# Reordering the tail of the attention pipeline: the last batch's denominator broadcasts, value products, probability splits and pair finishing

A Trainium2 kernel in raw Bass, reviewed for correctness before it was run.

## The reference

~~~python
import numpy as np
import jax
import jax.numpy as jnp
def _softmax(x, axis=-1):
    return jax.nn.softmax(x, axis=axis)
def _gelu(x):
    return jax.nn.gelu(x, approximate=True)
def _silu(x):
    return jax.nn.silu(x)
def _sigmoid(x):
    return jax.nn.sigmoid(x)
def _layernorm(x, axis=-1, eps=1e-05):
    m = jnp.mean(x, axis=axis, keepdims=True)
    v = jnp.var(x, axis=axis, keepdims=True)
    return (x - m) / jnp.sqrt(v + eps)
def _scatter_add(tgt, idx, src, axis=0):
    return tgt.at[idx].add(src)
def _segment_sum(src, seg, n):
    return jax.ops.segment_sum(src, seg, n)
kernel_name = 'mk_conv_seq_d1_conv_nchw256_r2_2ba782'
def setup_inputs(seed: int=0):
    np.random.seed(seed)
    _w = jnp.asarray
    def _rec_inputs():
        import jax
        import jax.numpy as jnp
        _gk = jax.random.key(seed)
        x = -0.0002928 + 1 * jax.random.normal(jax.random.fold_in(_gk, 1), (4, 128, 32, 32), jnp.float32)
        return x
    x = _rec_inputs()
    def _L0_conv_setup():
        import jax, jax.numpy as jnp
        import numpy as np
        GN_GROUPS = 8
        GN_EPS = 1e-05
        def _group_norm(x, w, b):
            B, C, H, W = x.shape
            g = x.reshape(B, GN_GROUPS, C // GN_GROUPS, H * W)
            mean = g.mean(axis=(2, 3), keepdims=True)
            var = g.var(axis=(2, 3), keepdims=True)
            g = (g - mean) * jax.lax.rsqrt(var + GN_EPS)
            h = g.reshape(B, C, H * W)
            return h * w[None, :, None] + b[None, :, None]
        key = jax.random.key(seed)
        ks = jax.random.split(key, 11)
        B, C, H, W = (4, 128, 32, 32)
        s = 1.0 / np.sqrt(C)
        inp = {'x': jax.random.normal(ks[0], (B, C, H, W), dtype=jnp.float32), 'gn_w': jnp.ones((C,), jnp.float32), 'gn_b': jnp.zeros((C,), jnp.float32), 'qw': jax.random.normal(ks[1], (C, C), jnp.float32) * s, 'qb': jnp.zeros((C,), jnp.float32), 'kw': jax.random.normal(ks[2], (C, C), jnp.float32) * s, 'kb': jnp.zeros((C,), jnp.float32), 'vw': jax.random.normal(ks[3], (C, C), jnp.float32) * s, 'vb': jnp.zeros((C,), jnp.float32), 'pw': jax.random.normal(ks[4], (C, C), jnp.float32) * s, 'pb': jnp.zeros((C,), jnp.float32)}
        return inp
    _L0_conv_all = _L0_conv_setup()
    _L0_conv_in = {k: v for k, v in _L0_conv_all.items() if k in ('gn_w', 'gn_b', 'qw', 'qb', 'kw', 'kb', 'vw', 'vb', 'pw', 'pb')}
    del _L0_conv_all
    return {'x': x, 'L0_conv_gn_w': _L0_conv_in['gn_w'], 'L0_conv_gn_b': _L0_conv_in['gn_b'], 'L0_conv_qw': _L0_conv_in['qw'], 'L0_conv_qb': _L0_conv_in['qb'], 'L0_conv_kw': _L0_conv_in['kw'], 'L0_conv_kb': _L0_conv_in['kb'], 'L0_conv_vw': _L0_conv_in['vw'], 'L0_conv_vb': _L0_conv_in['vb'], 'L0_conv_pw': _L0_conv_in['pw'], 'L0_conv_pb': _L0_conv_in['pb']}
def reference(x, L0_conv_gn_w, L0_conv_gn_b, L0_conv_qw, L0_conv_qb, L0_conv_kw, L0_conv_kb, L0_conv_vw, L0_conv_vb, L0_conv_pw, L0_conv_pb):
    import jax
    import jax.numpy as jnp
    def _L0_conv_ref(x, gn_w, gn_b, qw, qb, kw, kb, vw, vb, pw, pb):
        import jax, jax.numpy as jnp
        import numpy as np
        GN_GROUPS = 8
        GN_EPS = 1e-05
        def _group_norm(x, w, b):
            B, C, H, W = x.shape
            g = x.reshape(B, GN_GROUPS, C // GN_GROUPS, H * W)
            mean = g.mean(axis=(2, 3), keepdims=True)
            var = g.var(axis=(2, 3), keepdims=True)
            g = (g - mean) * jax.lax.rsqrt(var + GN_EPS)
            h = g.reshape(B, C, H * W)
            return h * w[None, :, None] + b[None, :, None]
        B, C, H, W = x.shape
        h = _group_norm(x, gn_w, gn_b)
        q = jnp.einsum('oc,bcn->bon', qw, h) + qb[None, :, None]
        k = jnp.einsum('oc,bcn->bon', kw, h) + kb[None, :, None]
        v = jnp.einsum('oc,bcn->bon', vw, h) + vb[None, :, None]
        attn = jnp.einsum('bcn,bcm->bnm', q, k) / jnp.sqrt(jnp.asarray(C, x.dtype))
        attn = jax.nn.softmax(attn, axis=-1)
        out = jnp.einsum('bnm,bcm->bcn', attn, v)
        out = jnp.einsum('oc,bcn->bon', pw, out) + pb[None, :, None]
        return x + out.reshape(B, C, H, W)
    def _gn(v, G=32, eps=1e-05):
        B_, C_, H_, W_ = v.shape
        g = v.reshape(B_, G, C_ // G, H_, W_)
        m = jnp.mean(g, axis=(2, 3, 4), keepdims=True)
        s = jnp.var(g, axis=(2, 3, 4), keepdims=True)
        return ((g - m) / jnp.sqrt(s + eps)).reshape(v.shape)
    def _ln_c(v, eps=1e-06):
        m = jnp.mean(v, axis=1, keepdims=True)
        s = jnp.var(v, axis=1, keepdims=True)
        return (v - m) / jnp.sqrt(s + eps)
    def _ln_t(v, eps=1e-05):
        m = jnp.mean(v, axis=-1, keepdims=True)
        s = jnp.var(v, axis=-1, keepdims=True)
        return (v - m) / jnp.sqrt(s + eps)
    def _to_tokens(v):
        B_, C_, H_, W_ = v.shape
        return v.reshape(B_, C_, H_ * W_).transpose(0, 2, 1)
    def _from_tokens(t, like):
        B_, C_, H_, W_ = like.shape
        return t.transpose(0, 2, 1).reshape(B_, C_, H_, W_)
    x = _L0_conv_ref(x, L0_conv_gn_w, L0_conv_gn_b, L0_conv_qw, L0_conv_qb, L0_conv_kw, L0_conv_kb, L0_conv_vw, L0_conv_vb, L0_conv_pw, L0_conv_pb)
    return x
_drawn_inputs = setup_inputs
def setup_inputs(seed=0):
    import zlib
    import numpy as np
    out = dict(_drawn_inputs(seed))
    spreads = {'L0_conv_gn_w': (1.0, 0.2),
     'L0_conv_gn_b': (0.0, 0.1),
     'L0_conv_qb': (0.0, 0.734),
     'L0_conv_kb': (0.0, 0.8),
     'L0_conv_vb': (0.0, 0.1),
     'L0_conv_pb': (0.0, 0.1)}
    factors = {}
    for name, (base, spread) in spreads.items():
        noise = np.random.default_rng([zlib.crc32(name.encode()), seed]).standard_normal(out[name].shape)
        drawn = base * np.exp(spread * noise) if base else spread * noise
        out[name] = jnp.asarray(drawn.astype(out[name].dtype))
    for name, factor in factors.items():
        out[name] = (out[name] * factor).astype(out[name].dtype)
    return out
~~~

## The kernel before

This version passed the check below.

~~~python
from contextlib import ExitStack
import concourse.bass as bass
from concourse import mybir
from concourse.alu_op_type import AluOpType as ALU
F32 = mybir.dt.float32
F32R = mybir.dt.float32r
ACT = mybir.ActivationFunctionType
AX = mybir.AxisListType
P = 128
Q = 32
NQ = P // Q
GROUPS = 8
EPS = 1e-5
BANK = 512
LAG = 12
AHEAD = 2
V_STEP = LAG - 9
RING = 3
TAIL_SPLIT = (1, 1, 2, 1, 1, 1, 1)
TAIL_MULTIPLIED = (1, 2, 1, 2, 2)
def build(nc, x, vectors, weights, out):
    B, C, N = x.shape
    CH = N // P
    KT = CH
    CQ = CH * Q
    HALVES = N // BANK
    PT = KT // 2
    GC = BANK // P
    VP = 2
    VT = KT // VP
    SCALE = float(C) ** -0.5
    CPG = C // GROUPS
    STEPS = B * CH
    L = B - 1
    PAIRS = CH // 2
    PN = 2 * P
    DIRECT = CH * L
    assert B > 2 and B % 2 == 0 and C == P and HALVES == 2 and 2 * NQ == CH and 2 * CQ == BANK and CQ * PT == N
    with ExitStack() as ctx:
        def sb(name, shape, dt=F32):
            return ctx.enter_context(nc.sbuf_tensor(name, shape, dt))
        def psum(name, shape):
            return ctx.enter_context(nc.psum_tensor(name, shape, F32))
        def sem(name):
            return ctx.enter_context(nc.semaphore(name))
        x_sb = sb("x_sb", [P, B, N])
        w_in = sb("w_in", [P, 4, P])
        QW, KW, PW, VW = range(4)
        cols = sb("cols", [P, 6])
        GNW, GNB, QB, KB, VB, PB = range(6)
        qb_scaled = sb("qb_scaled", [P, 1])
        out_bias = sb("out_bias", [P, 1])
        ident = sb("ident", [P, P])
        group_mean = sb("group_mean", [P, P])
        minus_half = sb("minus_half", [P, 1])
        warm = sb("warm", [P, 1])
        wqk_hi = sb("wqk_hi", [P, 2, P], F32R)
        wqk_lo = sb("wqk_lo", [P, 2, P], F32R)
        wpv = sb("wpv", [P, P])
        bn = sb("bn", [P, HALVES, 6])
        chan = sb("chan", [P, 2])
        gmean = sb("gmean", [P, 1])
        dmean = sb("dmean", [P, 1])
        cvar = sb("cvar", [P, 1])
        gvar = sb("gvar", [P, 1])
        rstd = sb("rstd", [P, 1])
        gscale = sb("gscale", [P, 1])
        gms = sb("gms", [P, 1])
        gshift = sb("gshift", [P, 1])
        h = sb("h", [P, 2, N])
        h_hi = sb("h_hi", [P, N], F32R)
        h_lo = sb("h_lo", [P, N], F32R)
        qk_hi = sb("qk_hi", [P, 2, N], F32R)
        qk_lo = sb("qk_lo", [P, 2, N], F32R)
        v_hi = sb("v_hi", [P, 2, KT, P], F32R)
        v_lo = sb("v_lo", [P, 2, KT, P], F32R)
        negmax = sb("negmax", [P, CH])
        den = sb("den", [P, CH])
        rden = sb("rden", [P, 2, CH])
        probs = sb("probs", [P, 2, N])
        pT = sb("pT", [P, NQ, KT, CQ])
        p_hi = sb("p_hi", [P, RING, PT, CQ], F32R)
        p_lo = sb("p_lo", [P, RING, PT, CQ], F32R)
        rden_bc = sb("rden_bc", [P, N])
        normed = sb("normed", [P, 2, BANK])
        vL_hi, vL_lo = (v[:, :].rearrange("p (t c) -> p t c", t=KT) for v in (h_hi, h_lo))
        rdenL_bc = h[:, (L + 1) % 2, :]
        blocks = [sb("blocks0", [P, NQ, KT, CH, Q]), None]
        with nc.sbuf_tensor("blocks1", [P, NQ, KT, CH, Q], F32) as blocks1:
            blocks[1] = blocks1
        pair_hi = sb("pair_hi", [P, 2, KT, 2, P], F32R)
        pair_lo = sb("pair_lo", [P, 2, KT, 2, P], F32R)
        S = psum("S", [P, 2, N])
        ACC = psum("ACC", [P, NQ, CQ])
        BC = psum("BC", [P, BANK])
        VT_PS = psum("VT_PS", [P, BANK])
        pair_out = [VT_PS[:, 0:PN], VT_PS[:, PN:2 * PN], VT_PS[:, 0:PN], ACC[:, 0, :]]
        x0_loaded = [sem(f"x0_loaded{f}") for f in range(HALVES)]
        xs_loaded, w_loaded, cols_loaded = map(sem, ("xs_loaded", "w_loaded", "cols_loaded"))
        ident_ready, gm_ready, half_ready = map(sem, ("ident_ready", "gm_ready", "half_ready"))
        qbs_ready, wqk_hi_ready, wqk_lo_ready = map(sem, ("qbs_ready", "wqk_hi_ready", "wqk_lo_ready"))
        pv_psum, wpv_ready, bias_ready = map(sem, ("pv_psum", "wpv_ready", "bias_ready"))
        bn_ready, chan_ready, gmean_psum, gmean_ready = map(sem, ("bn_ready", "chan_ready", "gmean_psum", "gmean_ready"))
        dmean_ready, cvar_ready, gvar_psum, gvar_ready = map(sem, ("dmean_ready", "cvar_ready", "gvar_psum", "gvar_ready"))
        rstd_ready, gscale_ready, gms_ready, gshift_ready = map(sem, ("rstd_ready", "gscale_ready", "gms_ready", "gshift_ready"))
        h_ready, h_hi_ready, h_lo_ready = map(sem, ("h_ready", "h_hi_ready", "h_lo_ready"))
        resid_ready = sem("resid_ready")
        k_psum, k_hi_ready, k_lo_ready = map(sem, ("k_psum", "k_hi_ready", "k_lo_ready"))
        q_psum, q_hi_ready, q_lo_ready = map(sem, ("q_psum", "q_hi_ready", "q_lo_ready"))
        v_psum, v_hi_ready, v_lo_ready = map(sem, ("v_psum", "v_hi_ready", "v_lo_ready"))
        scores_psum, negmax_ready, probs_ready, blocks_ready = map(sem, ("scores_psum", "negmax_ready", "probs_ready", "blocks_ready"))
        moved = [sem(f"moved{a}") for a in range(NQ)]
        MOVED = 16 * NQ
        p_hi_ready, p_lo_ready, part_done = map(sem, ("p_hi_ready", "p_lo_ready", "part_done"))
        rden_ready, bc_psum, bc_ready = map(sem, ("rden_ready", "bc_psum", "bc_ready"))
        pT_psum, pair_hi_ready, pair_lo_ready, pair_done = map(sem, ("pT_psum", "pair_hi_ready", "pair_lo_ready", "pair_done"))
        pair_normed, pair_out_ready = map(sem, ("pair_normed", "pair_out_ready"))
        normed_ready, out_ready, stored = map(sem, ("normed_ready", "out_ready", "stored"))
        def parts_of(c, lag, tail):
            t = c - CH * (L - 1) - lag
            if t < 0:
                return range(max(c - lag, 0), max(c - lag + 1, 0))
            first = CH * (L - 1) + sum(tail[:t])
            return range(first, first + sum(tail[t:t + 1]))
        def parts_split(c):
            return parts_of(c, LAG - AHEAD, TAIL_SPLIT)
        def parts_multiplied(c):
            return parts_of(c, LAG, TAIL_MULTIPLIED)
        block = ctx.enter_context(nc.Block())
        @block.sync
        def _(sp):
            for f in range(HALVES):
                cs = slice(BANK * f, BANK * (f + 1))
                sp.dma_start(x_sb[:, 0, cs], x[0, :, cs]).then_inc(x0_loaded[f], 16)
            sp.dma_start(cols[:, :], vectors).then_inc(cols_loaded, 16)
            sp.dma_start(w_in[:, :, :], weights.rearrange("n a b -> a n b")).then_inc(w_loaded, 16)
            sp.dma_start(x_sb[:, 1:B, :], x[1:B].rearrange("b c n -> c b n")).then_inc(xs_loaded, 16)
            for b in range(B):
                if b < L:
                    sp.wait_ge(blocks_ready, CH * (b + 1))
                    for a in range(NQ):
                        if b > 0:
                            sp.wait_ge(p_hi_ready, CH * (b - 1) + 2 * (a + 1))
                            sp.wait_ge(p_lo_ready, CH * (b - 1) + 2 * (a + 1))
                        for j in range(NQ):
                            sp.dma_start(pT[Q * j:Q * (j + 1), a].rearrange("p t n -> p (t n)"),
                                         blocks[b % 2][Q * a:Q * (a + 1), j].rearrange("p t c q -> p (t c q)"))\
                              .then_inc(moved[a], 16)
                if 0 < b < L:
                    sp.wait_ge(out_ready, 2 * b)
                    sp.dma_start(out[b - 1], x_sb[:, b - 1, :]).then_inc(stored, 16)
            sp.wait_ge(pair_out_ready, 2)
            sp.dma_start(out[L, :, 0:BANK], x_sb[:, L, 0:BANK]).then_inc(stored, 16)
            sp.wait_ge(out_ready, 2 * L)
            sp.dma_start(out[L - 1], x_sb[:, L - 1, :]).then_inc(stored, 16)
            for r in range(PAIRS // 2, PAIRS):
                sp.wait_ge(pair_out_ready, r + 1)
                cs = slice(PN * r, PN * (r + 1))
                sp.dma_start(out[L, :, cs], x_sb[:, L, cs]).then_inc(stored, 16)
            sp.wait_ge(stored, 16 * (B + PAIRS // 2))
        @block.tensor
        def _(pe):
            def group_means(b):
                pe.wait_ge(chan_ready, b + 1)
                pe.matmul(BC[:, 0:1], group_mean[:, :], chan[:, 0:1], start=True, stop=True).then_inc(gmean_psum, 1)
            def group_vars(b):
                pe.wait_ge(cvar_ready, b + 1)
                pe.matmul(BC[:, 2:3], group_mean[:, :], cvar[:, :], start=True, stop=True).then_inc(gvar_psum, 1)
            def project_k(b):
                if b > 0:
                    pe.wait_ge(probs_ready, CH * b - 1)
                for f in range(HALVES):
                    pe.wait_ge(h_hi_ready, HALVES * b + f + 1)
                    pe.wait_ge(h_lo_ready, HALVES * b + f + 1)
                    cs = slice(BANK * f, BANK * (f + 1))
                    pe.matmul(S[:, 0, cs], wqk_hi[:, 1, :], h_hi[:, cs], start=True, stop=False)
                    pe.matmul(S[:, 0, cs], wqk_lo[:, 1, :], h_hi[:, cs], start=False, stop=False)
                    pe.matmul(S[:, 0, cs], wqk_hi[:, 1, :], h_lo[:, cs], start=False, stop=True).then_inc(k_psum, 1)
            def project_q(b):
                if b > 0:
                    pe.wait_ge(probs_ready, CH * b)
                for f in range(HALVES):
                    cs = slice(BANK * f, BANK * (f + 1))
                    pe.matmul(S[:, 1, cs], wqk_lo[:, 0, :], h_hi[:, cs], start=True, stop=False)
                    pe.matmul(S[:, 1, cs], wqk_hi[:, 0, :], h_hi[:, cs], start=False, stop=False)
                    pe.matmul(S[:, 1, cs], wqk_hi[:, 0, :], h_lo[:, cs], start=False, stop=True).then_inc(q_psum, 1)
            def scores(c):
                b, i = c // CH, c % CH
                if i == 0:
                    pe.wait_ge(k_hi_ready, HALVES * (b + 1))
                    pe.wait_ge(k_lo_ready, HALVES * (b + 1))
                    pe.wait_ge(q_hi_ready, 2 * b + 1)
                    pe.wait_ge(q_lo_ready, 2 * b + 1)
                if i == 1:
                    pe.wait_ge(q_hi_ready, 2 * (b + 1))
                    pe.wait_ge(q_lo_ready, 2 * (b + 1))
                if c >= 2:
                    pe.wait_ge(probs_ready, c - 1)
                if c >= DIRECT + 2:
                    pe.wait_ge(pair_hi_ready, 2 * (c - 1 - DIRECT))
                    pe.wait_ge(pair_lo_ready, 2 * (c - 1 - DIRECT))
                qs = slice(P * i, P * (i + 1))
                for f in range(HALVES):
                    ks = slice(BANK * f, BANK * (f + 1))
                    pe.matmul(S[:, c % 2, ks], qk_hi[:, 0, qs], qk_hi[:, 1, ks], start=True, stop=False)
                    pe.matmul(S[:, c % 2, ks], qk_hi[:, 0, qs], qk_lo[:, 1, ks], start=False, stop=False)
                for f in range(HALVES):
                    ks = slice(BANK * f, BANK * (f + 1))
                    last = pe.matmul(S[:, c % 2, ks], qk_lo[:, 0, qs], qk_hi[:, 1, ks], start=False, stop=True)
                last.then_inc(scores_psum, 1)
            def value_part(m):
                b, n = m // CH, m % CH
                a, half = n // 2, n % 2
                if n == 0:
                    pe.wait_ge(v_hi_ready, VP * (b + 1))
                    pe.wait_ge(v_lo_ready, VP * (b + 1))
                if n % 4 == 0 and b > 0:
                    pe.wait_ge(normed_ready, 2 * (b - 1) + n // 4 + 1)
                pe.wait_ge(p_hi_ready, m + 1)
                pe.wait_ge(p_lo_ready, m + 1)
                for u in range(PT):
                    t = PT * half + u
                    pe.matmul(ACC[:, a, :], v_hi[:, b % 2, t, :], p_hi[:, m % RING, u, :], start=(t == 0), stop=False)
                    pe.matmul(ACC[:, a, :], v_hi[:, b % 2, t, :], p_lo[:, m % RING, u, :], start=False, stop=False)
                    last = pe.matmul(ACC[:, a, :], v_lo[:, b % 2, t, :], p_hi[:, m % RING, u, :],
                                     start=False, stop=(t == KT - 1))
                last.then_inc(part_done, 1)
            def broadcast_rden(k):
                b, g = k // 2, k % 2
                pe.wait_ge(rden_ready, k + 1)
                if k > 0:
                    pe.wait_ge(bc_ready, k)
                pe.wait_ge(gvar_ready, min(b + 3, B))
                for c in range(GC):
                    col = rden[:, b % 2, GC * g + c:GC * g + c + 1]
                    last = pe.transpose(BC[:, P * c:P * (c + 1)], col.to_broadcast([P, P]), ident[:, :])
                last.then_inc(bc_psum, 1)
            def transpose_probs(c):
                pe.wait_ge(probs_ready, c + 1)
                for t in range(KT):
                    last = pe.transpose(S[:, c % 2, P * t:P * (t + 1)], probs[:, c % 2, P * t:P * (t + 1)], ident[:, :])
                    if t % (KT // 2) == KT // 2 - 1:
                        last.then_inc(pT_psum, 1)
            def value_pair(r, half):
                if half == 0:
                    pe.wait_ge(v_hi_ready, VP * B)
                    pe.wait_ge(v_lo_ready, VP * B)
                    pe.wait_ge(pair_hi_ready, 4 * (r + 1))
                    pe.wait_ge(pair_lo_ready, 4 * (r + 1))
                    if r == 2:
                        pe.wait_ge(pair_normed, 2)
                    if r == 3:
                        pe.wait_ge(normed_ready, 2 * L - 1)
                for t in range(PT * half, PT * (half + 1)):
                    hi, lo = (p[:, r % 2, t].rearrange("p d q -> p (d q)") for p in (pair_hi, pair_lo))
                    pe.matmul(pair_out[r], vL_hi[:, t, :], hi, start=(t == 0), stop=False)
                    pe.matmul(pair_out[r], vL_hi[:, t, :], lo, start=False, stop=False)
                    last = pe.matmul(pair_out[r], vL_lo[:, t, :], hi, start=False, stop=(t == KT - 1))
                if half == 1:
                    last.then_inc(pair_done, 1)
            def value_tiles(b, p):
                if b + p > 0:
                    pe.wait_ge(v_hi_ready, VP * b + p)
                    pe.wait_ge(v_lo_ready, VP * b + p)
                for u in range(VT):
                    t = VT * p + u
                    last = pe.matmul(VT_PS[:, P * u:P * (u + 1)], h[:, b % 2, P * t:P * (t + 1)], wpv[:, :],
                                     start=True, stop=True)
                last.then_inc(v_psum, 1)
            pe.wait_ge(gm_ready, 3)
            group_means(0)
            group_vars(0)
            pe.wait_ge(w_loaded, 16)
            pe.wait_ge(gvar_ready, 1)
            pe.matmul(BC[:, 0:P], w_in[:, VW, :], w_in[:, PW, :], start=True, stop=True)
            pe.wait_ge(cols_loaded, 16)
            pe.matmul(BC[:, P:P + 1], w_in[:, PW, :], cols[:, VB:VB + 1], start=True, stop=True).then_inc(pv_psum, 1)
            pe.wait_ge(wqk_hi_ready, 2)
            pe.wait_ge(wqk_lo_ready, 2)
            project_k(0)
            project_q(0)
            pe.wait_ge(ident_ready, 1)
            for c in range(STEPS + 2):
                b, i = c // CH, c % CH
                if i == 0 and b < B:
                    for m in parts_multiplied(c):
                        value_part(m)
                if c < STEPS:
                    scores(c)
                if c > DIRECT and c <= STEPS:
                    transpose_probs(c - 1)
                if i != 0 or b == B:
                    for m in parts_multiplied(c):
                        value_part(m)
                if c >= DIRECT + 3:
                    value_pair((c - DIRECT - 3) // 2, (c - DIRECT - 3) % 2)
                if b < L and i == CH - 1:
                    project_k(b + 1)
                    project_q(b + 1)
                if 0 < b < B and i in (GC, GC + 1):
                    broadcast_rden(2 * (b - 1) + i - GC)
                if c == DIRECT + GC + 2 or c == STEPS:
                    broadcast_rden(2 * L + (c - DIRECT) // CH)
                if b < L and i == 2:
                    if b == 0:
                        pe.wait_ge(bias_ready, 1)
                        pe.wait_ge(wpv_ready, 1)
                    if b > 1:
                        pe.wait_ge(bc_ready, 2 * (b - 1))
                    group_means(b + 1)
                if b < L and i == 3:
                    group_vars(b + 1)
                if b < L and 0 <= i - V_STEP < VP:
                    if b == 0:
                        pe.wait_ge(wpv_ready, 1)
                    value_tiles(b, i - V_STEP)
                if b == L and i < VP:
                    value_tiles(L, i)
            value_pair(PAIRS - 1, 1)
        @block.scalar
        def _(act):
            def normalize_hi(b, f0, f1):
                act.wait_ge(gshift_ready, b + 1)
                if b > 0:
                    act.wait_ge(q_psum, HALVES * b)
                cs = slice(BANK * f0, BANK * f1)
                act.activation(h_hi[:, cs], x_sb[:, b, cs], ACT.Identity, bias=gshift[:, :], scale=gscale[:, :])\
                   .then_inc(h_hi_ready, f1 - f0)
            def add_k_bias(b):
                if b > 0:
                    act.wait_ge(scores_psum, CH * b)
                for f in range(HALVES):
                    act.wait_ge(k_psum, HALVES * b + f + 1)
                    cs = slice(BANK * f, BANK * (f + 1))
                    act.activation(qk_hi[:, 1, cs], S[:, 0, cs], ACT.Identity, bias=cols[:, KB:KB + 1])\
                       .then_inc(k_hi_ready, 1)
            def add_q_bias(b):
                for f in range(HALVES):
                    act.wait_ge(q_psum, 2 * b + f + 1)
                    cs = slice(BANK * f, BANK * (f + 1))
                    act.activation(qk_hi[:, 0, cs], S[:, 1, cs], ACT.Identity, bias=qb_scaled[:, :]).then_inc(q_hi_ready, 1)
            def exponentials(c):
                i = c % CH
                act.wait_ge(negmax_ready, c + 1)
                if c >= DIRECT + 2:
                    act.wait_ge(pT_psum, 2 * (c - 1 - DIRECT))
                elif c >= 2:
                    act.wait_ge(blocks_ready, c - 1)
                if c >= CH and i % GC == 0:
                    act.wait_ge(rden_ready, 2 * (c // CH - 1) + i // GC + 1)
                act.activation(probs[:, c % 2, :], S[:, c % 2, :], ACT.Exp, bias=negmax[:, i:i + 1],
                               accum_out=den[:, i:i + 1]).then_inc(probs_ready, 1)
            def split_probs(m):
                b, n = m // CH, m % CH
                a, half = n // 2, n % 2
                if half == 0:
                    act.wait_ge(moved[a], MOVED * (b + 1))
                if m >= RING:
                    act.wait_ge(part_done, m - RING + 1)
                    act.wait_ge(p_lo_ready, m - RING + 1)
                act.copy(p_hi[:, m % RING], pT[:, a, PT * half:PT * (half + 1), :]).then_inc(p_hi_ready, 1)
            def split_v(b, p):
                act.wait_ge(v_psum, VP * b + p + 1)
                if b == L:
                    act.copy(vL_hi[:, VT * p:VT * (p + 1), :],
                             VT_PS[:, :].rearrange("p (t c) -> p t c", t=VT)).then_inc(v_hi_ready, 1)
                    return
                if b > 1:
                    act.wait_ge(part_done, CH * (b - 1) - 1 + p)
                act.copy(v_hi[:, b % 2, VT * p:VT * (p + 1), :],
                         VT_PS[:, 0:VT * P].rearrange("p (t c) -> p t c", t=VT)).then_inc(v_hi_ready, 1)
            def split_pairs(c):
                r, d = (c - DIRECT) // 2, c % 2
                for f in range(2):
                    act.wait_ge(pT_psum, 2 * (c - DIRECT) + f + 1)
                    if c == DIRECT and f == 0:
                        for a in range(NQ):
                            act.wait_ge(moved[a], MOVED * (L - 1))
                    if r > 1:
                        act.wait_ge(pair_done, r - 1)
                        act.wait_ge(pair_lo_ready, 4 * (r - 1))
                    ts = slice(PT * f, PT * (f + 1))
                    act.copy(pair_hi[:, r % 2, ts, d, :], S[:, c % 2, BANK * f:BANK * (f + 1)]
                             .rearrange("p (t q) -> p t q", t=PT)).then_inc(pair_hi_ready, 1)
            act.wait_ge(half_ready, 1)
            act.activation(warm[:, :], minus_half[:, :], ACT.Exp)
            act.wait_ge(w_loaded, 16)
            act.mul(wqk_hi[:, 0, :], w_in[:, QW, :], SCALE).then_inc(wqk_hi_ready, 1)
            act.copy(wqk_hi[:, 1, :], w_in[:, KW, :]).then_inc(wqk_hi_ready, 1)
            for f in range(HALVES):
                normalize_hi(0, f, f + 1)
            act.wait_ge(qbs_ready, 1)
            add_k_bias(0)
            add_q_bias(0)
            for c in range(STEPS + 1):
                b, i = c // CH, c % CH
                if 0 < b < B and i == 0:
                    add_k_bias(b)
                    add_q_bias(b)
                if c > DIRECT:
                    split_pairs(c - 1)
                ahead = parts_split(c)
                for m in list(ahead)[:1]:
                    split_probs(m)
                if c < STEPS:
                    exponentials(c)
                for m in list(ahead)[1:]:
                    split_probs(m)
                if b < B and i == 1:
                    act.wait_ge(bias_ready, 1)
                    act.wait_ge(h_ready, HALVES * (b + 1))
                    act.wait_ge(h_hi_ready, HALVES * (b + 1))
                    act.activation(x_sb[:, b, :], x_sb[:, b, :], ACT.Identity, bias=out_bias[:, :])\
                       .then_inc(resid_ready, 1)
                if b < L and 0 <= i - V_STEP < VP:
                    split_v(b, i - V_STEP)
                if b == L and i < VP:
                    split_v(b, i)
                if 0 < b < B and i in (GC, GC + 1):
                    g = i - GC
                    act.wait_ge(bc_psum, 2 * (b - 1) + g + 1)
                    if b > 1:
                        act.wait_ge(normed_ready, 2 * (b - 1))
                    act.copy(rden_bc[:, BANK * g:BANK * (g + 1)], BC[:, :]).then_inc(bc_ready, 1)
                if c == DIRECT + GC + 2 or c == STEPS:
                    g = (c - DIRECT) // CH
                    act.wait_ge(bc_psum, 2 * L + g + 1)
                    act.wait_ge(v_psum, VP * L)
                    act.copy(rdenL_bc[:, BANK * g:BANK * (g + 1)], BC[:, :]).then_inc(bc_ready, 1)
                if b < L and i == CH - 3:
                    normalize_hi(b + 1, 0, HALVES)
        @block.vector
        def _(dve):
            def channel_stats(b, f):
                if b > 0:
                    dve.wait_ge(chan_ready, b)
                dve.bn_stats(bn[:, f, :], x_sb[:, b, BANK * f:BANK * (f + 1)]).then_inc(bn_ready, 1)
            def channel_means(b):
                dve.wait_ge(bn_ready, HALVES * (b + 1))
                if b > 0:
                    dve.wait_ge(gmean_psum, b)
                    dve.wait_ge(cvar_ready, b)
                dve.bn_aggr(chan[:, :], bn[:, :, :].rearrange("p a b -> p (a b)")).then_inc(chan_ready, 1)
            def channel_vars(b):
                dve.wait_ge(gmean_psum, b + 1)
                if b > 0:
                    dve.wait_ge(gms_ready, b)
                dve.tensor_copy(gmean[:, :], BC[:, 0:1]).then_inc(gmean_ready, 1)
                dve.wait_ge(gmean_ready, b + 1)
                dve.tensor_tensor(dmean[:, :], chan[:, 0:1], gmean[:, :], ALU.subtract).then_inc(dmean_ready, 1)
                dve.wait_ge(dmean_ready, b + 1)
                dve.scalar_tensor_tensor(cvar[:, :], dmean[:, :], dmean[:, 0:1], chan[:, 1:2], ALU.mult, ALU.add)\
                   .then_inc(cvar_ready, 1)
            def group_var(b):
                dve.wait_ge(gvar_psum, b + 1)
                dve.tensor_scalar(gvar[:, :], BC[:, 2:3], EPS, None, ALU.add).then_inc(gvar_ready, 1)
            def shift(b):
                dve.wait_ge(gscale_ready, b + 1)
                dve.tensor_tensor(gms[:, :], gmean[:, :], gscale[:, :], ALU.mult).then_inc(gms_ready, 1)
                dve.wait_ge(gms_ready, b + 1)
                dve.tensor_tensor(gshift[:, :], cols[:, GNB:GNB + 1], gms[:, :], ALU.subtract).then_inc(gshift_ready, 1)
            def normalize(b, f0, f1):
                dve.wait_ge(gshift_ready, b + 1)
                if b > 0:
                    dve.wait_ge(v_psum, VP * b)
                cs = slice(BANK * f0, BANK * f1)
                dve.tensor_scalar(h[:, b % 2, cs], x_sb[:, b, cs], gscale[:, :], gshift[:, :], ALU.mult, ALU.add)\
                   .then_inc(h_ready, f1 - f0)
            def split_k(b):
                for f in range(HALVES):
                    dve.wait_ge(k_hi_ready, HALVES * b + f + 1)
                    cs = slice(BANK * f, BANK * (f + 1))
                    dve.scalar_tensor_tensor(qk_lo[:, 1, cs], S[:, 0, cs], cols[:, KB:KB + 1], qk_hi[:, 1, cs].bitcast(F32),
                                             ALU.add, ALU.subtract).then_inc(k_lo_ready, 1)
            def split_q(b):
                for f in range(HALVES):
                    dve.wait_ge(q_hi_ready, 2 * b + f + 1)
                    cs = slice(BANK * f, BANK * (f + 1))
                    dve.scalar_tensor_tensor(qk_lo[:, 0, cs], S[:, 1, cs], qb_scaled[:, :], qk_hi[:, 0, cs].bitcast(F32),
                                             ALU.add, ALU.subtract).then_inc(q_lo_ready, 1)
            def row_max(c):
                i = c % CH
                dve.wait_ge(scores_psum, c + 1)
                dve.tensor_reduce(negmax[:, i:i + 1], S[:, c % 2, :], AX.X, ALU.max, negate=True)\
                   .then_inc(negmax_ready, 1)
            def transpose_blocks(c):
                b, i = c // CH, c % CH
                dve.wait_ge(probs_ready, c + 1)
                if i == 0 and b > 1:
                    for a in range(NQ):
                        dve.wait_ge(moved[a], MOVED * (b - 1))
                dve.transpose(blocks[b % 2][:, :, :, i, :].rearrange("p j t q -> p t j q"),
                              probs[:, c % 2, :].rearrange("p (t j q) -> p t j q", t=KT, j=NQ)).then_inc(blocks_ready, 1)
            def invert_denominators(c):
                b, i = c // CH, c % CH
                if i % GC == GC - 1:
                    g = i // GC
                    if b > 1:
                        dve.wait_ge(bc_psum, 2 * (b - 2) + g + 1)
                    dve.wait_ge(probs_ready, c + 1)
                    dve.reciprocal(rden[:, b % 2, GC * g:GC * (g + 1)], den[:, GC * g:GC * (g + 1)])\
                       .then_inc(rden_ready, 1)
            def divide(b, half):
                dve.wait_ge(part_done, CH * b + 4 * (half + 1))
                dve.wait_ge(bc_ready, 2 * (b + 1))
                if b > 0:
                    dve.wait_ge(out_ready, 2 * (b - 1) + half + 1)
                a = slice(2 * half, 2 * half + 2)
                dve.tensor_tensor(normed[:, half, :].rearrange("p (c a q) -> p c a q", c=CH, a=2),
                                  ACC[:, a, :].rearrange("p a (c q) -> p c a q", c=CH),
                                  rden_bc[:, :].rearrange("p (c a q) -> p c a q", c=CH, a=NQ)[:, :, a, :], ALU.mult)\
                   .then_inc(normed_ready, 1)
            def split_v(b, p):
                dve.wait_ge(v_hi_ready, VP * b + p + 1)
                ts = slice(VT * p, VT * (p + 1))
                hi, lo = (vL_hi, vL_lo) if b == L else (v_hi[:, b % 2], v_lo[:, b % 2])
                dve.tensor_tensor(lo[:, ts, :], VT_PS[:, :].rearrange("p (t c) -> p t c", t=VT),
                                  hi[:, ts, :].bitcast(F32), ALU.subtract).then_inc(v_lo_ready, 1)
            def split_pairs(c):
                r, d = (c - DIRECT) // 2, c % 2
                for f in range(2):
                    dve.wait_ge(pair_hi_ready, 2 * (c - DIRECT) + f + 1)
                    if r > 1:
                        dve.wait_ge(pair_done, r - 1)
                    ts = slice(PT * f, PT * (f + 1))
                    dve.tensor_tensor(pair_lo[:, r % 2, ts, d, :], S[:, c % 2, BANK * f:BANK * (f + 1)]
                                      .rearrange("p (t q) -> p t q", t=PT),
                                      pair_hi[:, r % 2, ts, d, :].bitcast(F32), ALU.subtract).then_inc(pair_lo_ready, 1)
            def finish_pair(r):
                dve.wait_ge(bc_ready, 2 * L + r // 2 + 1)
                dve.wait_ge(pair_done, r + 1)
                cs = slice(PN * r, PN * (r + 1))
                dve.tensor_tensor(rdenL_bc[:, cs], pair_out[r], rdenL_bc[:, cs], ALU.mult).then_inc(pair_normed, 1)
                dve.wait_ge(pair_normed, r + 1)
                dve.wait_ge(resid_ready, B)
                dve.tensor_tensor(x_sb[:, L, cs], rdenL_bc[:, cs], x_sb[:, L, cs], ALU.add).then_inc(pair_out_ready, 1)
            dve.memset(minus_half[:, :], -0.5).then_inc(half_ready, 1)
            for f in range(HALVES):
                dve.wait_ge(x0_loaded[f], 16)
                channel_stats(0, f)
            channel_means(0)
            dve.wait_ge(cols_loaded, 16)
            dve.tensor_scalar(qb_scaled[:, :], cols[:, QB:QB + 1], SCALE, None, ALU.mult).then_inc(qbs_ready, 1)
            channel_vars(0)
            group_var(0)
            for w, scale in ((QW, SCALE), (KW, 1.0)):
                dve.wait_ge(wqk_hi_ready, w + 1)
                dve.scalar_tensor_tensor(wqk_lo[:, w, :], w_in[:, w, :], scale, wqk_hi[:, w, :].bitcast(F32),
                                         ALU.mult, ALU.subtract).then_inc(wqk_lo_ready, 1)
            shift(0)
            for f in range(HALVES):
                normalize(0, f, f + 1)
                dve.wait_ge(h_ready, f + 1)
                dve.wait_ge(h_hi_ready, f + 1)
                cs = slice(BANK * f, BANK * (f + 1))
                dve.tensor_tensor(h_lo[:, cs], h[:, 0, cs], h_hi[:, cs].bitcast(F32), ALU.subtract).then_inc(h_lo_ready, 1)
            dve.wait_ge(pv_psum, 1)
            dve.tensor_copy(wpv[:, :], BC[:, 0:P]).then_inc(wpv_ready, 1)
            dve.tensor_tensor(out_bias[:, :], BC[:, P:P + 1], cols[:, PB:PB + 1], ALU.add).then_inc(bias_ready, 1)
            split_k(0)
            split_q(0)
            for c in range(STEPS + 1):
                b, i = c // CH, c % CH
                if 0 < b < B and i == 0:
                    split_k(b)
                    split_q(b)
                    transpose_blocks(c - 1)
                    invert_denominators(c - 1)
                if b < L and i == 3:
                    channel_vars(b + 1)
                if c < STEPS:
                    row_max(c)
                if 0 < c <= DIRECT and i > 0:
                    transpose_blocks(c - 1)
                    invert_denominators(c - 1)
                if c > DIRECT:
                    split_pairs(c - 1)
                    invert_denominators(c - 1)
                if b < L and i == 3:
                    group_var(b + 1)
                if b < L and i == 4:
                    shift(b + 1)
                    normalize(b + 1, 0, HALVES)
                if LAG + 4 <= c < STEPS and (c - LAG) % 4 == 0:
                    m = c - LAG - 4
                    divide(m // CH, m % CH // 4)
                if b < L and i < HALVES:
                    if c == 0:
                        dve.wait_ge(xs_loaded, 16)
                    channel_stats(b + 1, i)
                if b < L and i == 1:
                    channel_means(b + 1)
                if b < L and 0 <= i - V_STEP < VP:
                    split_v(b, i - V_STEP)
                if b == L and i < VP:
                    split_v(b, i)
                if c == DIRECT + 7:
                    divide(L - 1, 0)
                    finish_pair(0)
                    finish_pair(1)
            divide(L - 1, 1)
            finish_pair(2)
            finish_pair(3)
        @block.gpsimd
        def _(pool):
            def group_scale(b):
                pool.wait_ge(gvar_ready, b + 1)
                if b > 0:
                    pool.wait_ge(h_ready, HALVES * b)
                    pool.wait_ge(h_hi_ready, HALVES * b)
                pool.tensor_tensor(rstd[:, :], gvar[:, :], minus_half[:, :], ALU.pow).then_inc(rstd_ready, 1)
                pool.wait_ge(rstd_ready, b + 1)
                pool.tensor_tensor(gscale[:, :], rstd[:, :], cols[:, GNW:GNW + 1], ALU.mult).then_inc(gscale_ready, 1)
            def split_h(b):
                pool.wait_ge(h_ready, HALVES * (b + 1))
                pool.wait_ge(h_hi_ready, HALVES * (b + 1))
                pool.wait_ge(q_psum, HALVES * b)
                pool.tensor_tensor(h_lo[:, :], h[:, b % 2, :], h_hi[:, :].bitcast(F32), ALU.subtract)\
                    .then_inc(h_lo_ready, HALVES)
            def split_probs(m):
                n = m % CH
                a, half = n // 2, n % 2
                pool.wait_ge(p_hi_ready, m + 1)
                pool.tensor_tensor(p_lo[:, m % RING], pT[:, a, PT * half:PT * (half + 1), :],
                                   p_hi[:, m % RING].bitcast(F32), ALU.subtract).then_inc(p_lo_ready, 1)
            def add_residual(b, half):
                pool.wait_ge(normed_ready, 2 * b + half + 1)
                pool.wait_ge(resid_ready, b + 1)
                xs = x_sb[:, b, :].rearrange("p (c h r) -> p c h r", c=CH, h=2)[:, :, half, :]
                pool.tensor_tensor(xs, normed[:, half, :].rearrange("p (c r) -> p c r", c=CH), xs, ALU.add)\
                    .then_inc(out_ready, 1)
            pool.memset(ident[:, :], 0.0).then_inc(gm_ready, 1)
            pool.wait_ge(gm_ready, 1)
            pool.affine_select(out=ident[:, :], in_=ident[:, :], compare_op=ALU.not_equal, fill=1.0, base=0,
                               pattern=[[-1, P]], channel_multiplier=1).then_inc(ident_ready, 1)
            gm = group_mean[:, :].rearrange("p (g c) -> p g c", g=GROUPS)
            pool.memset(group_mean[:, :], 1.0 / CPG).then_inc(gm_ready, 1)
            pool.wait_ge(gm_ready, 2)
            pool.affine_select(out=gm, in_=gm, compare_op=ALU.is_ge, fill=0.0, base=0,
                               pattern=[[-CPG, GROUPS], [0, CPG]], channel_multiplier=1).then_inc(ident_ready, 1)
            pool.wait_ge(ident_ready, 2)
            pool.affine_select(out=gm, in_=gm, compare_op=ALU.is_ge, fill=0.0, base=CPG - 1,
                               pattern=[[CPG, GROUPS], [0, CPG]], channel_multiplier=-1).then_inc(gm_ready, 1)
            pool.wait_ge(half_ready, 1)
            pool.wait_ge(cols_loaded, 16)
            group_scale(0)
            for c in range(STEPS + 1):
                b, i = c // CH, c % CH
                for m in parts_split(c):
                    split_probs(m)
                if b < L and i == 3:
                    group_scale(b + 1)
                if b < L and i == CH - 3:
                    split_h(b + 1)
                if c >= LAG + 4 and (c - LAG) % 4 == 0 and c < STEPS:
                    m = c - LAG - 4
                    add_residual(m // CH, m % CH // 4)
                if c == DIRECT + 7:
                    add_residual(L - 1, 0)
            add_residual(L - 1, 1)
def kernel(x, L0_conv_gn_w, L0_conv_gn_b, L0_conv_qw, L0_conv_qb, L0_conv_kw, L0_conv_kb,
           L0_conv_vw, L0_conv_vb, L0_conv_pw, L0_conv_pb):
    import numpy as np
    import concourse.bacc as bacc
    from concourse.bass_utils import run_bass_kernel_spmd
    B, C, H, W = x.shape
    given = {
        "x": np.asarray(x).reshape(B, C, H * W),
        "vectors": np.stack([L0_conv_gn_w, L0_conv_gn_b, L0_conv_qb, L0_conv_kb, L0_conv_vb, L0_conv_pb], axis=1),
        "weights": np.stack([np.transpose(L0_conv_qw), np.transpose(L0_conv_kw), np.transpose(L0_conv_pw), L0_conv_vw]),
    }
    arrays = {name: np.ascontiguousarray(a) for name, a in given.items()}
    nc = bacc.Bacc("TRN2", target_bir_lowering=False, num_devices=1)
    ins = {n: nc.dram_tensor(n, a.shape, mybir.dt.from_np(a.dtype), kind="ExternalInput").ap()
           for n, a in arrays.items()}
    out = nc.dram_tensor("out", arrays["x"].shape, F32, kind="ExternalOutput").ap()
    build(nc, **ins, out=out)
    got = run_bass_kernel_spmd(nc, [arrays], core_ids=[0])
    return got.results[0]["out"].reshape(B, C, H, W)
~~~

## The change

The change shortens the tail in which the last batch takes the direct pair path while the previous batch's value products drain. The denominator broadcasts for the last batch and one value product per step move ahead of the probability transposes on the tensor engine, so that engine has work while it waits for the exponentials. On the vector engine, reciprocals go ahead of the pair splits, and the first two pairs are finished before the last row maximum, which frees their PSUM space and starts their store earlier. The final probability split moves up one step, so step 32 carries none.

~~~diff
--- before.py
+++ after.py
@@ -15,9 +15,9 @@
 LAG = 12
 AHEAD = 2
 V_STEP = LAG - 9
 RING = 3
-TAIL_SPLIT = (1, 1, 2, 1, 1, 1, 1)
+TAIL_SPLIT = (1, 1, 2, 1, 1, 2)
 TAIL_MULTIPLIED = (1, 2, 1, 2, 2)
 def build(nc, x, vectors, weights, out):
     B, C, N = x.shape
     CH = N // P
@@ -286,22 +286,27 @@
                     for m in parts_multiplied(c):
                         value_part(m)
                 if c < STEPS:
                     scores(c)
+                if c == DIRECT + GC + 2:
+                    broadcast_rden(2 * L)
+                if c == STEPS:
+                    broadcast_rden(2 * L + 1)
+                if i != 0 or b == B:
+                    for m in parts_multiplied(c)[:1]:
+                        value_part(m)
                 if c > DIRECT and c <= STEPS:
                     transpose_probs(c - 1)
                 if i != 0 or b == B:
-                    for m in parts_multiplied(c):
+                    for m in parts_multiplied(c)[1:]:
                         value_part(m)
                 if c >= DIRECT + 3:
                     value_pair((c - DIRECT - 3) // 2, (c - DIRECT - 3) % 2)
                 if b < L and i == CH - 1:
                     project_k(b + 1)
                     project_q(b + 1)
                 if 0 < b < B and i in (GC, GC + 1):
                     broadcast_rden(2 * (b - 1) + i - GC)
-                if c == DIRECT + GC + 2 or c == STEPS:
-                    broadcast_rden(2 * L + (c - DIRECT) // CH)
                 if b < L and i == 2:
                     if b == 0:
                         pe.wait_ge(bias_ready, 1)
                         pe.wait_ge(wpv_ready, 1)
@@ -399,13 +404,13 @@
                     add_q_bias(b)
                 if c > DIRECT:
                     split_pairs(c - 1)
                 ahead = parts_split(c)
-                for m in list(ahead)[:1]:
+                for m in ahead[:1]:
                     split_probs(m)
                 if c < STEPS:
                     exponentials(c)
-                for m in list(ahead)[1:]:
+                for m in ahead[1:]:
                     split_probs(m)
                 if b < B and i == 1:
                     act.wait_ge(bias_ready, 1)
                     act.wait_ge(h_ready, HALVES * (b + 1))
@@ -567,16 +572,19 @@
                     transpose_blocks(c - 1)
                     invert_denominators(c - 1)
                 if b < L and i == 3:
                     channel_vars(b + 1)
+                if c == DIRECT + 7:
+                    finish_pair(0)
+                    finish_pair(1)
                 if c < STEPS:
                     row_max(c)
                 if 0 < c <= DIRECT and i > 0:
                     transpose_blocks(c - 1)
                     invert_denominators(c - 1)
                 if c > DIRECT:
+                    invert_denominators(c - 1)
                     split_pairs(c - 1)
-                    invert_denominators(c - 1)
                 if b < L and i == 3:
                     group_var(b + 1)
                 if b < L and i == 4:
                     shift(b + 1)
@@ -595,10 +603,8 @@
                 if b == L and i < VP:
                     split_v(b, i)
                 if c == DIRECT + 7:
                     divide(L - 1, 0)
-                    finish_pair(0)
-                    finish_pair(1)
             divide(L - 1, 1)
             finish_pair(2)
             finish_pair(3)
         @block.gpsimd
~~~

## The check

The check is the build for the chip, then a run in the instruction-level simulator with its race detector on. The run must end, and the outputs must be finite and agree with the reference within bounds. The ways it can end:

A. it passes
B. a data race: two accesses to the same memory (SBUF, PSUM or DRAM) that nothing orders, a PSUM bank conflict among them
C. a semaphore race: a wait that different increments can meet, or an increment or clear that is not ordered with a wait and can change what the wait sees
D. deadlock or hang: instructions wait on each other for ever, whether the build finds the cycle, the simulator stops, or the run times out
E. NaN or inf turns up in an output or on the way
F. wrong values: finite, but they differ from the reference by more than the check allows
G. a read of memory that was never written or still holds another tile's data, or an access out of bounds
H. the build refuses the kernel: no space, an operand or instruction that the hardware rules do not allow, or a check of the builder such as low-precision accumulation
I. the chip stops the program with an error

## The review, before the run

Constants: CH=8, L=3, DIRECT=24, STEPS=32, RING=3.

**Part schedule.** The new `TAIL_SPLIT` gives parts 16, 17, 18–19, 20, 21, 22–23 at c=26..31. `TAIL_MULTIPLIED` gives 16, 17–18, 19, 20–21, 22–23 at c=28..32. All 24 parts appear once. The `[:1]` and `[1:]` slices work on a `range` and issue nothing twice. At c=8, 16 and 24 both guarded loops are skipped.

**Deadlock.**
- The value part now ahead of `transpose_probs(c - 1)` must not need a split from ACT's same trip, because `split_pairs(c - 1)` comes first there. Parts 13–17, 19, 20 and 22 at c=25–32 were all split by trip c-1 or earlier. Safe.
- `split_probs(23)` at c=31 needs `part_done` 21. That is part 20, issued on PE right after `scores(31)`, whose waits are met by trip 30. Safe.
- `broadcast_rden(6)` at c=30 needs `rden_ready` 7 (DVE c=28) and `bc_ready` 6 (ACT c=29). `broadcast_rden(7)` at c=32 needs `rden_ready` 8, which `invert_denominators(31)` now gives before `split_pairs(31)`. Safe.
- `finish_pair(0)` and `finish_pair(1)` ahead of `row_max(31)` need `bc_ready` 7, `pair_done` 2 and `resid_ready` 4. All come from ACT and PE trips up to 30. Safe.
- Pool runs splits 22 and 23 and then `add_residual(2, 0)`. Of the parts, `divide(2, 0)` needs only those through part 19, so there is no cycle.

**Buffers.**
- `p_hi[2]` is rewritten for part 23 after `part_done` 21 and `p_lo_ready` 21. Safe.
- BC: each broadcast waits for the previous copy with `pe.wait_ge(bc_ready, k)`. Safe.
- `rdenL_bc` aliases `h[:, 0]`. Its write waits for `v_psum` 6, and DVE reads it after `bc_ready`. Safe.
- `den` and `rden`: moving the reciprocal keeps its `probs_ready` and `bc_psum` waits. Safe.
- ACC: divides and parts remain ordered per bank by `part_done` and `normed_ready`. Safe.

**Least trusted place: VT_PS around `finish_pair(0)`.** `pair_out[0]` is `VT_PS[:, 0:PN]` and `pair_out[1]` is `VT_PS[:, PN:2 * PN]`. These are two halves of one 2 KiB bank, on all partitions. `finish_pair(0)` reads the first half after only `bc_ready` 7 and `pair_done` 1. PE writes the second half in `value_pair(1, 0)` at c=29 and `value_pair(1, 1)` at c=30.

Before the change, `broadcast_rden(6)` stood after `value_pair(1, 1)` in PE's c=30 trip. `bc_ready` 7 therefore implied that pair 1 was finished. The broadcast now stands right after `scores(30)`, ahead of `value_part(19)`, `transpose_probs(29)` and `value_pair(1, 1)`, so that implication is gone.

No other path restores it:
- DVE's preceding `split_pairs(29)` proves only that the transposes of step 29 are done. Its own pair wait is `pair_done` 1.
- ACT's trip 30 waits for part 18, `negmax` 31, `pT_psum` 12 and `bc_psum` 7. None of these follows `value_pair(1, 1)`.
- On DVE, `pair_done` 2 is first awaited by `finish_pair(1)`, after the read.

The bytes are disjoint and the numbers would be right. However, a PE write and a DVE read of one bank are unordered. The Trainium skill's PSUM page says such accesses collide per bank and quadrant even at disjoint columns. The kernel orders by bank elsewhere: `value_pair(2, 0)` waits for `pair_normed` 2, though it overwrites only pair 0's half. Having `finish_pair(0)` wait for `pair_done` 2 would restore the order.

ACT still runs a split and an exponential before its BC copy, so the two may not overlap in simulated time. A checker that looks only at overlap or bytes would pass this version.

**Numerics, shapes, initialisation.** Operands, dtypes and accumulation flags are unchanged, and each accumulation group keeps its own order.

Chances: A 0.25, B 0.66, C 0.02, D 0.03, E 0.005, F 0.015, G 0.005, H 0.01, I 0.005.

Forecast: B

## The result

The version failed with a data race.

~~~text
PsumBankConflict: PSUM bank conflict (core 0): DVE READ(VT_PS) and the earlier PE WRITE(VT_PS) both use PSUM bank 7, partitions 0-31, and nothing orders them: the earlier instruction is PE instruction #640 and engine DVE is only synchronized with PE instructions through #628. Two engines may not access one 2048-byte PSUM bank within the same 32-partition quadrant at the same time, reads included and whether or not their bytes overlap (here partitions 0-127 on PE and 0-127 on DVE): the bank is one single-ported RAM per partition and the hardware does not arbitrate. On trn2 the NEFF runs to completion and NRT reports TRAINIUM_NC_ERROR_TYPE_PSUM_COLLISION (NRT_EXEC_COMPLETED_WITH_ERR, code 1004), a colliding read can return corrupted data and a colliding Activation or DVE write is mostly dropped; measured for every pairing of a PE write, an Activation read or write and a DVE read or write in one block, clean across quadrants and across banks. Order the two with a semaphore wait, or put them on different banks. (neuron-cc's scheduler fences such pairs, in a pass concourse does not run; Tile serializes the accesses to each PSUM bank.)
Prior Instruction I-980 :  PE Matmult out=[dt.float32@VT_PS_set+256:[[512, 128], [1, 256]]] in=[dt.float32r@pair_hi_set+3840:[[4096, 128], [1, 256]], dt.float32r@h_lo_set+896:[[1024, 128], [1, 128]]] start_tensor_calc=False stop_tensor_calc=True tile_size=(128, 128) tile_position=(0, 0)  update:S[pair_done]++1
Current Instruction I-1808 : DVE TensorTensor wait:S[pair_done]>=1 out=[dt.float32@h_set:[[2048, 128], [1, 256]]] in=[dt.float32@VT_PS_set:[[512, 128], [1, 256]], dt.float32@h_set:[[2048, 128], [1, 256]]] op=AluOpType.mult  update:S[pair_normed]++1
~~~

## The repair

A later version passed the same check. Against the failing version:

~~~diff
--- before.py
+++ after.py
@@ -533,7 +533,7 @@
                                       pair_hi[:, r % 2, ts, d, :].bitcast(F32), ALU.subtract).then_inc(pair_lo_ready, 1)
             def finish_pair(r):
                 dve.wait_ge(bc_ready, 2 * L + r // 2 + 1)
-                dve.wait_ge(pair_done, r + 1)
+                dve.wait_ge(pair_done, max(r + 1, 2))
                 cs = slice(PN * r, PN * (r + 1))
                 dve.tensor_tensor(rdenL_bc[:, cs], pair_out[r], rdenL_bc[:, cs], ALU.mult).then_inc(pair_normed, 1)
                 dve.wait_ge(pair_normed, r + 1)
~~~

## Why

`VT_PS` is one PSUM bank holding two results side by side: `pair_out` gives pair 0 `VT_PS[:, 0:PN]` and pair 1 `VT_PS[:, PN:2 * PN]`. `finish_pair(0)` reads the first half on the vector engine, while `value_pair(1, 0)` and `value_pair(1, 1)` write the second half on the tensor engine. Their bytes are disjoint, but they share the bank and all 128 partitions.

The message names exactly these two. The matmul writes `VT_PS_set+256` and reads `pair_hi_set+3840`. With 2048 elements per pair slot and 256 per `t`, 3840 is 2048 + 7 * 256, so r = 1 and t = 7. That is the last matmul of `value_pair(1, 1)`, the one that increments `pair_done`. The DVE instruction reads `VT_PS_set` from column 0, writes `h_set` from 0 and waits for `pair_done` >= 1, so it is the multiply in `finish_pair(0)`.

In PE's trip c=30 the new order is `scores(30)`, `broadcast_rden(6)`, `value_part(19)`, `transpose_probs(29)`, `value_pair(1, 1)`. The last call has no wait and issues 4 * 3 = 12 matmuls. Taking one number per matmul, they are #629 to #640, and #628 is the last transpose of step 29. That fits `split_pairs(29)`, which reaches DVE through `pT_psum` 12 and `pair_hi_ready` 12.

On DVE, `finish_pair(0)` now stands near the top of trip 31. Before the multiply it waits for `bc_ready` 7 and `pair_done` 1. `bc_ready` 7 follows `broadcast_rden(6)`, which comes before `value_pair(1, 1)` on PE. `pair_done` 1 is pair 0 alone. Neither wait follows #640.

Before the change two facts gave the order:
- `broadcast_rden(6)` was issued after `value_pair(1, 1)` in trip 30, so `bc_ready` 7 implied it.
- `finish_pair(0)` came after `row_max(31)`. Its `scores_psum` 32 comes from `scores(31)`, which PE issues in the next trip. `split_pairs(30)` also stood ahead and waited on later transposes.

By this trace, either the old broadcast position or the old `finish_pair` position alone would have kept the order. By the same trace, the fault needs both moves. Neither half-change was run.

The repair changes one line: `dve.wait_ge(pair_done, max(r + 1, 2))`. For r = 0 the wait becomes 2. For r = 1, 2 and 3 it stays 2, 3 and 4. The second `pair_done` increment comes on the last matmul of `value_pair(1, 1)`, so the read now follows every write of pair 1. The next PE write to the bank, `value_pair(2, 0)`, already waits for `pair_normed` 2. This orders the two accesses and so cures the fault. It adds no cycle, because `value_pair(1, 1)` needs nothing from `finish_pair`. `finish_pair(1)` directly behind needed `pair_done` 2 anyway.

The new `TAIL_SPLIT`, the `range` slices, the split of the value-part loop, the move of `broadcast_rden(2 * L + 1)` and the swap of `invert_denominators` with `split_pairs` have nothing to do with it. All of them stand unchanged in the version that passed.

The evidence does not settle whether the two instructions overlapped in simulated time, since the message speaks only of missing order. It also does not show that the outputs of the failing version would have been right.

## On a chip

It can do harm: the Trainium skill, "PSUM — Partial Sum Buffer", reports that a TensorE write and a VectorE read of one bank and quadrant at the same time raise `PSUM_COLLISION` (status 1004) even at disjoint columns, and that colliding reads mostly return wrong data. The result of pair 0 could then be wrong for the last batch. Whether the two meet in time in this kernel is not shown; no chip run appears above.

## The review in hindsight

The review chose B and named the pair of accesses in the message: `finish_pair(0)` reading one half of `VT_PS` while `value_pair(1, 1)` writes the other. The deciding step was to treat the halves as one bank, then ask what `bc_ready` 7 implied before and after `broadcast_rden(6)` moved, and to close the other routes with `pair_done` 1 and `pT_psum` 12. The fix it proposed, a wait for `pair_done` 2, is the repair.

One omission is real. What it says of the broadcast move, "so that implication is gone", is right, but its account of the lost order names no other support that the change removed. The old `finish_pair(0)` also stood behind `row_max(31)`, whose `scores_psum` 32 comes from a PE instruction after `value_pair(1, 1)`. Moving `finish_pair` ahead of it was just as necessary to the fault. The diff shows both moves.

## What to carry to other kernels

When work is moved earlier on an engine, list what each old position implied through program order and other waits, and check that an explicit wait still covers it. For PSUM, ask this per 2 KiB bank and 32-partition quadrant rather than per byte range: a reader of one half of a bank must also be ordered with another engine's write of the other half in the same quadrants. A wait that counts only the reader's own result, such as `r + 1` for r = 0, is not enough by itself when another engine may still be writing a neighbour's result to the same bank and quadrants.
